# A change to a kernel

A Trainium2 kernel in raw Bass. Each change is traced through the code before it is run; then its result is given, and at the end why.

## The inputs

From the reference program:

~~~python
kernel_name = 'mk_gnn_ffn_d1_gnn_r8_933d51'
~~~

The reference program's inputs, by name, type and shape:

~~~text
x: float32 [1250, 512]
src: int32 [20000]
dst: int32 [20000]
L0_gnn_W_self: float32 [512, 512]
L0_gnn_W_neigh: float32 [512, 512]
L0_gnn_b: float32 [512]
L0_ffn_w_gate: float32 [1408, 512]
L0_ffn_w_up: float32 [1408, 512]
L0_ffn_w_down: float32 [512, 1408]
~~~

## The kernel

This version passes the check below. Parts that the changes do not touch are left out, as marked.

~~~python
from contextlib import ExitStack
import concourse.bass as bass
from concourse import mybir
F32 = mybir.dt.float32
F32R = mybir.dt.float32r
BF16 = mybir.dt.bfloat16
U16 = mybir.dt.uint16
I32 = mybir.dt.int32
ALU = mybir.AluOpType
ACT = mybir.ActivationFunctionType
P = 128
WIN = 40
# ... lines 13 to 15 left out
Q_EPS = 1e-5
SLOPE = 0.01
def gnn_ffn(nc, x, src, dst, w_self, w_neigh, bias, w_gate, w_up, w_down, out):
    N, D = x.shape
    E = src.shape[0]
    F = w_gate.shape[0]
    TP = 125
    NT = N // TP
    KD = D // P
    NF = F // P
    NC = -(-E // P)
    NCP = 160
    EPD = E // N
    STEP = P // EPD
    LEAD = (WIN - STEP) // 2
    NB = -(-N // WIN)
    assert (N, D, E, F) == (TP * NT, 512, EPD * N, 1408) and NC == 157 and WIN % STEP == 0
# ... lines 33 to 40 stand in the diff
    base = 17408
# ... lines 42 to 49 stand in the diff
    assert base <= 229368, base
    used = {"small": 0}
    def place(name, shape, dt, region, offset=0):
        return nc.alloc_sbuf_tensor_at(name, shape, dt, offset=at[region] + offset)
    def small(name, shape, dt):
        width = {F32: 4, F32R: 4, I32: 4, BF16: 2, U16: 2}[dt]
        for n in shape[1:]:
# ... lines 57 to 63 stand in the diff
    tq_d = place("tq_d", [P, KD, F], BF16, "tq_d")
# ... lines 65 to 75 stand in the diff
    assert RW == D and MAGS * RW * 4 <= HOT * NT * WIN * 2 + 96
    y_hi = place("y_hi", [TP, NT, D], F32R, "y")
    y_lo = place("y_lo", [TP, NT, D], F32R, "y", NT * D * 4)
# ... lines 79 to 85 stand in the diff
    h_lo = place("h_lo", [P, h_slots, CW], F32R, "y", h_slots * CW * 4)
    g_acc = place("g_acc", [P, 2, CW], F32, "y", 8 * CW * 4)
    u_acc = place("u_acc", [P, 2, CW], F32, "y", 10 * CW * 4)
    sg = place("sg", [P, 2, CW], F32, "y", 12 * CW * 4)
    hh = place("hh", [P, 2, CW], F32, "y", 14 * CW * 4)
    t_gu = place("t_gu", [P, 2, 2, D], F32R, "a")
    t_d = place("t_d", [P, 2, D], F32R, "a", 16 * D)
# ... lines 93 to 99 stand in the diff
    ones_r = small("ones_r", [P, 2], F32R)
    eps = small("eps", [P, 1], F32)
    iota = small("iota", [P, 512], U16)
    win0 = small("win0", [P, NCP], F32)
    dst_f = small("dst_f", [P, NCP], F32)
    src_hi = small("src_hi", [P, NCP], F32)
    src_lo = small("src_lo", [P, NCP], F32)
    key = small("key", [P, NCP], F32)
# ... lines 108 to 114 stand in the diff
    thr = small("thr", [P, 132], F32)
    bn = small("bn", [P, NT, 6], F32)
    mv = small("mv", [P, NT, 2], F32)
    sd = small("sd", [P, NT], F32)
    rs = small("rs", [P, NT], F32)
    rdeg = small("rdeg", [P, NT], F32)
# ... lines 121 to 123 left out
    mv1 = small("mv1", [P, NT, 2], F32)
    sd1 = small("sd1", [P, NT], F32)
    rs1 = small("rs1", [P, NT], F32)
# ... lines 127 to 133 stand in the diff
        bank = [ctx.enter_context(nc.psum_tensor(f"bank{i}", [P, 512], F32)) for i in range(8)]
        def bf(i):
            return bank[i][:, :].bitcast(BF16)
        def sem(name):
            return ctx.enter_context(nc.semaphore(name))
        const_done = sem("const_done")
# ... lines 140 to 142 left out
        w_neigh_in = sem("w_neigh_in")
        w_self_in = sem("w_self_in")
        bias_in = sem("bias_in")
        raw_in = [sem(f"raw_in{i}") for i in range(RAWS)]
        out_done = sem("out_done")
        prep = sem("prep")
# ... lines 149 to 156 left out
        y_ready = sem("y_ready")
        z_ready = sem("z_ready")
        yhi_done = sem("yhi_done")
        ylo_done = sem("ylo_done")
        z_out = sem("z_out")
        z_done = sem("z_done")
        src_wide = sem("src_wide")
        hot_made = sem("hot_made")
        hot_used = sem("hot_used")
        block_done = sem("block_done")
# ... lines 167 to 172 stand in the diff
        def chunks_in(slot):
            def upto(s):
# ... lines 175 to 184 left out
        loads = []
# ... lines 186 to 195 left out
        job_load = [(l, i) for l, (_, n) in enumerate(loads) for i in range(n)]
        JOBS = len(job_load)
        load_end = [sum(n for _, n in loads[:l + 1]) for l in range(len(loads))]
# ... lines 199 to 204 left out
        def raw_of(j):
            l, i = job_load[j]
            return raw[:, l % RAWS, i * P:(i + 1) * P]
# ... lines 208 to 214 stand in the diff
                return max(0, min(JOBS1, -(-JOBS1 * (s - lag + 1) // (SLOTS - 16))))
            return range(upto(slot - 1), upto(slot))
        GB, GC = 50, 32
        GK, GQ = N // GB, NCP // GC
        gen_hot = sem("gen_hot")
        gen_used = sem("gen_used")
        gen_out = sem("gen_out")
        gen_sum = sem("gen_sum")
        gen_taken = sem("gen_taken")
        deg_rows = sem("deg_rows")
        deg_row_out = sem("deg_row_out")
        deg_ready = sem("deg_ready")
        rdeg_done = sem("rdeg_done")
        n_ready = sem("n_ready")
        hsum = sem("hsum")
        leaky = sem("leaky")
        squares = sem("squares")
# ... lines 232 to 235 left out
        root1 = sem("root1")
        rstd1 = sem("rstd1")
# ... lines 238 to 249 stand in the diff
        NU = len(UNITS)
        assert NU == 3 * NF and CT[2][1] * TQ <= CW + CT[2][0] * TQ
        unit = {fc: u for u, fc in enumerate(UNITS)}
# ... lines 253 to 269 left out
        for n in range(NU + LAG):
# ... lines 271 to 275 left out
            for u in FINAL:
                if n == (u + LAG + 1 if u < NU - 3 else NU + LAG - 1):
                    for t in range(*CT[UNITS[u][1]]):
# ... lines 279 to 285 stand in the diff
                added[p] = len(added) + 1
        out_of = {t: v for v in FINAL for t in range(*CT[UNITS[v][1]])}
# ... lines 288 to 323 left out
        def nodes_of(u):
            a, b = CT[UNITS[u][1]]
            return slice(a * TQ, b * TQ)
# ... lines 327 to 417 stand in the diff
            def load_x(g):
                a, b = LN_GROUPS[g]
                rows = x[a * TP:b * TP, :].rearrange("(t p) d -> p t d", p=TP)
# ... lines 421 to 427 stand in the diff
                n = E // P - P
                sp.dma_start(e_i[0:n, 2 * i + 1, :], v[P * P:(P + n) * P].rearrange("(c e) -> c e", e=P)).then_inc(edges_in, 16)
# ... lines 430 to 436 stand in the diff
            for l, (w, n) in enumerate(loads):
                if l >= RAWS:
                    sp.wait_ge(ternary, load_end[l - RAWS])
                sp.dma_start(raw[:, l % RAWS, 0:n * P], w).then_inc(raw_in[l % RAWS], 16)
            for t, what in pieces:
                if what == "O":
                    if by_act(t, what):
                        sp.wait_ge(d_added, added[t, what])
# ... lines 445 to 450 left out
        def _(pool):
# ... lines 452 to 455 left out
            for m in (ident, ident_b):
                nc.gpsimd.affine_select(out=m[:], in_=m[:], compare_op=ALU.is_equal, fill=0.0, base=0,
                                        pattern=[[-1, P]], channel_multiplier=1).then_inc(const_done, 1)
            nc.gpsimd.iota(win0[:], pattern=[[STEP, NCP]], base=-LEAD, channel_multiplier=0,
                           allow_small_or_imprecise_dtypes=True).then_inc(const_done, 1)
            nc.gpsimd.iota(iota[:], pattern=[[1, 512]], base=0, channel_multiplier=0,
                           allow_small_or_imprecise_dtypes=True).then_inc(const_done, 1)
            nc.gpsimd.iota(blk0[:], pattern=[[GB, GK]], base=0, channel_multiplier=0,
# ... lines 464 to 489 stand in the diff
                    w = width(u)
                    pool.wait_ge(silu_done, u + 1)
# ... lines 492 to 494 left out
                    nc.gpsimd.tensor_tensor(hh[:, u % 2, 0:w], sg[:, u % 2, 0:w], u_acc[:, u % 2, 0:w], ALU.mult).then_inc(h_done, 1)
# ... lines 496 to 509 left out
        def _(act):
# ... lines 511 to 520 left out
            def batches_in(slot):
                cs = chunks_in(slot + 3)
                return [c // SB for c in cs if c % SB == 0]
            def abs_of(j):
                l, i = job_load[j]
                act.wait_ge(raw_in[l % RAWS], 16 * (l // RAWS + 1))
                if i == 0 and l >= MAGS:
                    act.wait_ge(ternary, load_end[l - MAGS])
# ... lines 529 to 535 stand in the diff
                    act.wait_ge(prep, 6)
                for b in batches_in(slot):
                    spread_src(b)
                if slot == 0:
# ... lines 540 to 542 left out
                    nc.scalar.activation(xnT[:, 0, 0:KD * TP], bank[3][:, 0:KD * TP], ACT.Copy).then_inc(xnT_done, 1)
# ... lines 544 to 546 left out
                if slot == 11:
                    layernorm_root(LN_GROUPS[3], stats, mv, sd, root)
# ... lines 549 to 557 stand in the diff
                if slot < SLOTS:
                    for j in jobs_in(slot, 6):
                        abs_of(j)
                    for k in blocks_ending(slot):
                        act.wait_ge(block_done, k + 1)
                        n = min(WIN, N - k * WIN)
                        nc.scalar.activation(
# ... lines 565 to 573 stand in the diff
            def normalize1(t):
                act.wait_ge(rstd1, 2 * t + 2)
                if t >= 2:
                    act.wait_ge(x1n_T, t - 1)
                nc.scalar.activation(xn[0:TP, t % 2, :], x_sb[:, t, :], ACT.Identity, bias=shift[0:TP, t:t + 1],
# ... lines 579 to 585 stand in the diff
            def ternary_out(f, down):
                act.wait_ge(t_ready, turn_T["T", f, down] + 1)
                if f >= 2:
                    act.wait_ge(piece_ready, index[last_of[f - 2], "D0" if down else "U3"] + 1)
                if not down:
                    nc.scalar.activation(t_gu[:, f % 2, :, :].rearrange("p a d -> p (a d)"), bf(7)[:, 0:2 * D],
                                         ACT.Sign).then_inc(t_done, 1)
                else:
                    nc.scalar.activation(t_d[:, f % 2, :], bf(7)[:, 0:D], ACT.Sign).then_inc(t_done, 1)
            for n in range(NT):
                if n == NT - 1:
                    act.wait_ge(n_ready, NT)
                    ternary_out(0, 0)
                act.wait_ge(leaky, n + 1)
                if n >= 1:
                    act.wait_ge(squares, n)
                nc.scalar.activation(bank[3][0:TP, :], z[:, n, :], ACT.Square, accum_out=ss[0:TP, n:n + 1]).then_inc(squares, 1)
                act.wait_ge(squares, n + 1)
# ... lines 604 to 609 left out
                else:
                    if n >= 3:
# ... lines 612 to 619 stand in the diff
                nc.scalar.activation(to, bank_of(u, what)[:, 0:width(u)], ACT.Copy, scale=nscale[:, j:j + 1]).then_inc(act_took, 1)
# ... lines 621 to 674 left out
        def _(dve):
            steps = [0]
            def link(ins):
                steps[0] += 1
                ins.then_inc(prep, 1)
                dve.wait_ge(prep, steps[0])
# ... lines 681 to 692 left out
            def reciprocals(i):
                a, b = LN_GROUPS[i]
                dve.wait_ge(root, i + 1)
# ... lines 696 to 705 stand in the diff
            reciprocals(0)
            normalize(0)
            dve.wait_ge(edges_in, 96)
            nc.vector.tensor_copy(e_f[:], e_i[:]).then_inc(prep, 1)
# ... lines 710 to 723 left out
            link(nc.vector.scalar_tensor_tensor(out=tmp[:], in0=key[:], scalar=1.0, in1=win0[:], op0=ALU.add, op1=ALU.mult))
            link(nc.vector.tensor_scalar(key[:], tmp[:], 1.0, None, ALU.subtract))
# ... lines 726 to 734 stand in the diff
                    statistics(LN_GROUPS[2])
# ... lines 736 to 749 left out
                if slot < SLOTS:
                    for c in chunks_in(slot + 1):
# ... lines 752 to 756 left out
                        if c >= HOT:
                            dve.wait_ge(hot_used, c - HOT + 1)
                        nc.vector.tensor_scalar(hot_dst[:, c % HOT, :], iota[:, 0:NT * WIN], key[:, c:c + 1], None,
# ... lines 760 to 777 stand in the diff
                nc.vector.scalar_tensor_tensor(out=z[:, t, :], in0=z[:, t, :], scalar=SLOPE, in1=z[:, t, :],
                                               op0=ALU.mult, op1=ALU.max).then_inc(leaky, 1)
            def residual(t, between=None):
# ... lines 781 to 783 left out
                nc.vector.reciprocal(inv[0:TP, t:t + 1], nrm[0:TP, t:t + 1]).then_inc(inv_done, 1)
# ... lines 785 to 793 left out
            def shift1(t):
                dve.wait_ge(root1, t + 1)
                nc.vector.reciprocal(rs1[0:TP, t:t + 1], sd1[0:TP, t:t + 1]).then_inc(rstd1, 1)
                dve.wait_ge(rstd1, 2 * t + 1)
                nc.vector.scalar_tensor_tensor(out=shift[0:TP, t:t + 1], in0=mv1[0:TP, t, 0:1], scalar=-1.0, in1=rs1[0:TP, t:t + 1],
                                               op0=ALU.mult, op1=ALU.mult).then_inc(rstd1, 1)
            def x1_low(t):
                dve.wait_ge(xhi_done, t + 1)
                nc.vector.tensor_tensor(x1_lo[:, t, 0:KD * TQ], x1_bank(t)[:, 0:KD * TQ],
                                        x1_hi[:, t, :, :].rearrange("p k s -> p (k s)").bitcast(F32),
                                        ALU.subtract).then_inc(xlo_done, 1)
            for n in range(NT):
                neighbour_sum(n)
                if n >= 1:
                    residual(n - 1, between=n)
                else:
                    leak(n)
                if n >= 2:
                    shift1(n - 2)
                if n >= 4:
# ... lines 814 to 819 stand in the diff
                w, k, j = width(u), int(what[1]), job_of(u, what)
                to = {"G": g_acc[:, u % 2, 0:w], "U": u_acc[:, u % 2, 0:w], "D": acc[:, k, nodes_of(u)]}[what[0]]
                dve.wait_ge(piece_ready, index[u, what] + 1)
# ... lines 823 to 840 left out
            for n in range(NU + LAG):
# ... lines 842 to 862 left out
                for t, what in pieces:
                    if what == "O" and n == turn_of[t, what] and not by_act(t, what):
                        dve.wait_ge(piece_ready, index[t, what] + 1)
                        nc.vector.tensor_tensor(x_sb[:, t, :], bank_of(t, what)[0:TP, :], x_sb[:, t, :],
                                                ALU.add).then_inc(dve_took, 1)
        @block.tensor
        def _(pe):
            def transpose_xn(t, ready, to, done, n=TP):
                pe.wait_ge(ready, t + 1)
# ... lines 872 to 877 stand in the diff
                for k, d0, w0, n in parts:
                    if c == first_chunk[k] and k >= 3:
                        pe.wait_ge(block_out, k - 2)
                    last = nc.tensor.matmul(
# ... lines 882 to 884 left out
                        start=c == first_chunk[k], stop=c == last_chunk[k], skip_group_check=True)
                    if c == last_chunk[k]:
# ... lines 887 to 893 stand in the diff
                if i == 0:
                    pe.wait_ge(xnT_done, t + 1)
# ... lines 896 to 906 stand in the diff
                    pe.wait_ge(prep, 2)
                    for e, (rows, col) in enumerate(((P, 0), (32, P), (P, NCP), (32, NCP + P))):
                        last = nc.tensor.transpose(bank[5][:, col:col + rows], e_f[0:rows, e, :], ident[0:rows, 0:rows])
                    last.then_inc(edges_T, 1)
                if slot == 5:
# ... lines 912 to 928 stand in the diff
                            last = nc.tensor.transpose(bf(7)[:, a * D + k * P:a * D + (k + 1) * P],
                                                       tq_gu[:, a * NF + f, k * P:(k + 1) * P], ident_b[:])
                else:
# ... lines 932 to 966 stand in the diff
                if through7[i - 1][0] == "T":
                    pe.wait_ge(t_done, turn_T[through7[i - 1]] + 1)
                else:
                    pe.wait_ge(xlo_done, through7[i - 1][1] + 1)
# ... lines 971 to 974 left out
            for i, (u, what) in enumerate(pieces):
                if i >= len(RING):
# ... lines 977 to 984 stand in the diff
                    for o in range(1, KD):
                        if by_act(v, f"D{o}"):
                            pe.wait_ge(d_added, added[v, f"D{o}"])
                    for k in range(KD):
                        last = nc.tensor.transpose(bank_of(u, what)[0:TP, k * P:(k + 1) * P], acc[:, k, u * TQ:u * TQ + TP], ident[:])
                    last.then_inc(piece_ready, 1)
# ... lines 991 to 1032 left out
~~~

## The check

Each version is built for the chip and then run in the instruction-level simulator with its race detector on. The run must end, and the outputs must be finite and agree with the reference within bounds. A version can fail by a data race, a semaphore race, a deadlock, NaN or inf, wrong values, a read of memory that it has not written, or a refusal by the build. The simulator fills memory that was never written with NaN and refuses most reads of bytes that still belong to an earlier tile.

## Change 1, to the kernel above

~~~diff
--- before.py
+++ after.py
@@ -33,8 +33,9 @@
     HOT = 5
     RW = 4 * P
     RAWS = 4
-    ROW = [(0, 418), (418, 416), (834, 416)]
-    ROW_BANK = [2, 3, 1]
+    DEG = [(0, 3), (3, 6), (6, NT)]
+    DEG_SLOT = [36, 57]
+    DEG_COL = 500
     TQ = 126
     CT = [(0, 3), (3, 6), (6, NT)]
     CW = 512
@@ -42,8 +43,8 @@
     at = {}
     for name, size in (
         ("x", NT * D * 4), ("tq_gu", 2 * NF * D * 2), ("tq_d", KD * F * 2), ("xz", NT * D * 4), ("raw", RAWS * RW * 4),
-        ("w", KD * 2 * D * 4), ("hot", HOT * NT * WIN * 2 + 96), ("y", 2 * NT * D * 4), ("a", NT * N * 4),
-        ("xn", 2 * D * 4), ("small", 12288),
+        ("w_n", KD * D * 4), ("hot", HOT * NT * WIN * 2 + 96), ("w_s", KD * D * 4), ("y", 2 * NT * D * 4), ("a", NT * N * 4),
+        ("xn", 2 * D * 4), ("small", 13184),
     ):
         at[name] = base
         base += -(-size // 32) * 32
@@ -57,7 +58,7 @@
             width *= n
         o = used["small"]
         used["small"] = o + -(-width // 32) * 32
-        assert used["small"] <= 12288, 0
+        assert used["small"] <= 13184, 0
         return place(name, shape, dt, "small", o)
     x_sb = place("x_sb", [TP, NT, D], F32, "x")
     tq_gu = place("tq_gu", [P, 2 * NF, D], BF16, "tq_gu")
@@ -65,11 +66,11 @@
     xnT = place("xnT", [P, NT, D], F32, "xz")
     z = place("z", [TP, NT, D], F32, "xz")
     raw = place("raw", [P, RAWS, RW], F32, "raw")
-    w_sb = place("w_sb", [P, KD, 2 * D], F32, "w")
+    w_n = place("w_n", [P, KD, D], F32, "w_n")
+    w_s = place("w_s", [P, KD, D], F32, "w_s")
     hot_dst = place("hot_dst", [P, HOT, NT * WIN], BF16, "hot")
     SB, SBS = 8, 3
     hot_src = place("hot_src", [P, SBS, SB, P], BF16, "tq_d")
-    deg_row = place("deg_row", [2, N], F32, "w")
     MAGS = 2
     mag_early = place("mag_early", [P, MAGS, RW], F32, "y", (2 * NT - MAGS) * D * 4)
     mag_late = place("mag_late", [P, MAGS, RW], F32, "hot")
@@ -79,7 +80,7 @@
     a_t = place("a_t", [TP, NT, N], F32R, "a")
     e_i = place("e_i", [P, 4, P], I32, "a")
     e_f = place("e_f", [P, 4, P], F32, "a", 4 * P * 4)
-    x1_hi = place("x1_hi", [P, NT, KD, TQ], F32R, "w")
+    x1_hi = place("x1_hi", [P, NT, KD, TQ], F32R, "w_n")
     x1_lo = place("x1_lo", [P, NT, KD * P], F32R, "xz")
     h_slots = 4
     h_hi = place("h_hi", [P, h_slots, CW], F32R, "y")
@@ -93,7 +94,8 @@
     acc = place("acc", [P, KD, NT * TQ], F32, "a", 24 * D)
     d_one = place("d_one", [P, 3, 2, CW], F32, "a", 32512)
     assert 24 * D + KD * NT * TQ * 4 <= 32512 and 32512 + 6 * CW * 4 <= NT * N * 4
-    assert 16 * CW * 4 <= at["a"] - at["y"] and NT * KD * TQ * 4 <= at["y"] - at["w"]
+    assert 16 * CW * 4 <= at["a"] - at["y"] and NT * KD * TQ * 4 <= at["y"] - at["w_n"]
+    assert 4 * KD * TQ * 4 <= at["hot"] - at["w_n"] and 6 * KD * TQ * 4 <= at["w_s"] - at["w_n"]
     ident = small("ident", [P, P], F32)
     ident_b = small("ident_b", [P, P], BF16)
     ones = small("ones", [P, P], F32)
@@ -108,7 +110,6 @@
     tmp = small("tmp", [P, NCP], F32)
     inside = small("inside", [P, 1], F32)
     flag = small("flag", [P, 1], I32)
-    good = small("good", [P, 1], F32)
     bias_b = small("bias_b", [P, D], F32)
     absum = small("absum", [P, 132], F32)
     nscale = small("nscale", [P, 132], F32)
@@ -127,7 +128,7 @@
     shift = small("shift", [P, NT], F32)
     hot_gen = place("hot_gen", [P, NT * 50], BF16, "hot")
     src_gen = place("src_gen", [P, P], BF16, "hot", 1024)
-    deg_sum = small("deg_sum", [P, NT], F32)
+    deg_row = small("deg_row", [2, DEG_COL], F32)
     blk0 = small("blk0", [P, 25], F32)
     xn = place("xn", [TQ, 2, D], F32, "xn")
     with ExitStack() as ctx:
@@ -167,6 +168,7 @@
         block_out = sem("block_out")
         abs_done = sem("abs_done")
         scales = sem("scales")
+        nscales = sem("nscales")
         ternary = sem("ternary")
         SLOTS = 8 * NT
         FIRST = 6
@@ -208,7 +210,10 @@
         def mag_of(j):
             l, i = job_load[j]
             return (mag_early if l < LOADS1 else mag_late)[:, l % MAGS, i * P:(i + 1) * P]
-        LOADS1 = 2 * NF + 3
+        Z1 = list(range(0, NT, 2))
+        Z2 = list(range(1, NT, 2))
+        z_place = {t: i for i, t in enumerate(Z1 + Z2)}
+        LOADS1 = 15
         JOBS1 = load_end[LOADS1 - 1]
         def jobs_in(slot, lag):
             def upto(s):
@@ -238,12 +243,12 @@
         normed1 = sem("normed1")
         x1n_T = sem("x1n_T")
         def x1_bank(t):
-            return bank[4 + t % 2 if t < 7 else 7]
+            return bank[t % 2 if t < 7 else 7]
         xhi_done = sem("xhi_done")
         xlo_done = sem("xlo_done")
         NL = len(loads) - LOADS1
         def down_jobs(n):
-            lo, hi = (LOADS1 + max(0, min(NL, 3 * i // 2)) for i in (n, n + 1))
+            lo, hi = (LOADS1 + max(0, min(NL, 3 * i + (i > 0))) for i in (n, n + 1))
             return range(load_end[lo - 1], load_end[hi - 1])
         UNITS = [(0, 0), (0, 1), (1, 0), (1, 1), (0, 2), (1, 2)]
         UNITS += [(f, c) for f in range(2, NF - 2) for c in range(3)] + [(f, c) for c in (2, 0, 1) for f in (NF - 2, NF - 1)]
@@ -279,7 +284,7 @@
                         pieces.append((t, "O"))
                         turn_of[t, "O"] = n
         index = {p: i for i, p in enumerate(pieces)}
-        RING = [2, 6, 0, 1, 5, 3, 4]
+        RING = [2, 6, 1, 0, 4, 3, 5]
         added = {}
         for p in pieces:
             if by_act(*p) and (p[1] == "O" or p[1][0] == "D" and UNITS[p[0]][0]):
@@ -327,91 +332,80 @@
         def job_of(u, what):
             f, k = UNITS[u][0], int(what[1])
             return {"G": KD * f + k, "U": KD * (NF + f) + k, "D": 2 * KD * NF + down_order.index((k, f))}[what[0]]
-        def general_dve(dve):
-            any_outside = dve.value_load(flag[0:1, 0:1])
+        def general_dve(dve, any_outside):
             with dve.If(any_outside):
                 dve.wait_ge(block_out, NB)
                 dve.wait_ge(hot_used, NC - 1)
                 dve.sem_inc(gen_out, 1)
-                dve.sem_inc(gen_taken, 1)
-                for sweep in range(2):
+                with dve.Fori(0, GK) as k:
                     with dve.Fori(0, GQ) as q:
-                        with dve.Fori(0, GK) as k:
-                            cs = bass.ds(q * GC, GC)
-                            dve.drain()
-                            dve.wait_ge(gen_sum, 1 + (sweep * GQ + q) * NT)
-                            nc.vector.tensor_scalar(tmp[:, 0:GC], dst_f[:, cs], blk0[:, bass.ds(k, 1)], None, ALU.subtract)
-                            dve.drain()
-                            nc.vector.tensor_scalar(win0[:, 0:GC], tmp[:, 0:GC], 0.0, None, ALU.is_ge)
-                            dve.drain()
-                            nc.vector.scalar_tensor_tensor(out=win0[:, 0:GC], in0=tmp[:, 0:GC], scalar=float(GB - 1),
-                                                           in1=win0[:, 0:GC], op0=ALU.is_le, op1=ALU.mult)
-                            nc.vector.scalar_tensor_tensor(out=key[:, 0:GC], in0=src_hi[:, cs], scalar=float(GB),
-                                                           in1=tmp[:, 0:GC], op0=ALU.mult, op1=ALU.add)
-                            dve.drain()
-                            nc.vector.scalar_tensor_tensor(out=tmp[:, 0:GC], in0=key[:, 0:GC], scalar=1.0, in1=win0[:, 0:GC],
-                                                           op0=ALU.add, op1=ALU.mult)
-                            dve.drain()
-                            nc.vector.tensor_scalar(key[:, 0:GC], tmp[:, 0:GC], 1.0, None, ALU.subtract)
-                            dve.drain()
-                            nc.vector.tensor_copy(tmp[:, 0:GC], src_lo[:, cs])
-                            dve.drain()
-                            done = ((sweep * GQ + q) * GK + k) * GC
-                            for j in range(GC):
-                                dve.wait_ge(gen_used, 1 + done + j)
-                                nc.vector.tensor_scalar(src_gen[:, 0:TP], iota[:, 0:TP], tmp[:, j:j + 1], None, ALU.is_equal)
-                                nc.vector.tensor_scalar(hot_gen[:, 0:NT * GB], iota[:, 0:NT * GB], key[:, j:j + 1], None,
-                                                        ALU.is_equal).then_inc(gen_hot, 1)
-                            dve.wait_ge(gen_used, 1 + done + GC)
-                            for s in range(NT):
-                                last = nc.vector.tensor_scalar(a_t[:, s, bass.ds(k * GB, GB)], bank[7][0:TP, s * GB:(s + 1) * GB],
-                                                               1.0, None, ALU.mult)
-                            last.then_inc(gen_out, 1)
-                        for t in range(NT):
-                            dve.wait_ge(gen_sum, 1 + (sweep * GQ + q) * NT + t + 1)
-                            if sweep == 0:
-                                nc.vector.tensor_copy(tmp[0:TP, 0:1], bank[6][0:TP, 0:1])
-                                dve.drain()
-                                nc.vector.tensor_tensor(deg_sum[0:TP, t:t + 1], deg_sum[0:TP, t:t + 1], tmp[0:TP, 0:1],
-                                                        ALU.add).then_inc(gen_taken, 1)
-                            else:
-                                nc.vector.scalar_tensor_tensor(out=z[:, t, :], in0=bank[6][0:TP, :], scalar=deg_sum[0:TP, t:t + 1],
-                                                               in1=z[:, t, :], op0=ALU.mult, op1=ALU.add).then_inc(gen_taken, 1)
-                    if sweep == 0:
+                        cs = bass.ds(q * GC, GC)
                         dve.drain()
-                        nc.vector.tensor_scalar(rdeg[0:TP, :], deg_sum[0:TP, :], 1.0, None, ALU.max)
+                        nc.vector.tensor_scalar(tmp[:, 0:GC], dst_f[:, cs], blk0[:, bass.ds(k, 1)], None, ALU.subtract)
                         dve.drain()
-                        nc.vector.reciprocal(deg_sum[0:TP, :], rdeg[0:TP, :])
+                        nc.vector.tensor_scalar(win0[:, 0:GC], tmp[:, 0:GC], 0.0, None, ALU.is_ge)
                         dve.drain()
-        def general_pe(pe):
-            any_outside = pe.value_load(flag[0:1, 0:1])
+                        nc.vector.scalar_tensor_tensor(out=win0[:, 0:GC], in0=tmp[:, 0:GC], scalar=float(GB - 1),
+                                                       in1=win0[:, 0:GC], op0=ALU.is_le, op1=ALU.mult)
+                        nc.vector.scalar_tensor_tensor(out=key[:, 0:GC], in0=src_hi[:, cs], scalar=float(GB),
+                                                       in1=tmp[:, 0:GC], op0=ALU.mult, op1=ALU.add)
+                        dve.drain()
+                        nc.vector.scalar_tensor_tensor(out=tmp[:, 0:GC], in0=key[:, 0:GC], scalar=1.0, in1=win0[:, 0:GC],
+                                                       op0=ALU.add, op1=ALU.mult)
+                        dve.drain()
+                        nc.vector.tensor_scalar(key[:, 0:GC], tmp[:, 0:GC], 1.0, None, ALU.subtract)
+                        dve.drain()
+                        nc.vector.tensor_copy(tmp[:, 0:GC], src_lo[:, cs])
+                        dve.drain()
+                        done = (k * GQ + q) * GC
+                        for j in range(GC):
+                            dve.wait_ge(gen_used, 1 + done + j)
+                            nc.vector.tensor_scalar(src_gen[:, 0:TP], iota[:, 0:TP], tmp[:, j:j + 1], None, ALU.is_equal)
+                            nc.vector.tensor_scalar(hot_gen[:, 0:NT * GB], iota[:, 0:NT * GB], key[:, j:j + 1], None,
+                                                    ALU.is_equal).then_inc(gen_hot, 1)
+                    dve.wait_ge(gen_used, 1 + (k + 1) * (GQ * GC))
+                    for s in range(NT):
+                        last = nc.vector.tensor_scalar(a_t[:, s, bass.ds(k * GB, GB)], bank[7][0:TP, s * GB:(s + 1) * GB],
+                                                       1.0, None, ALU.mult)
+                    last.then_inc(gen_out, 1)
+                for c, (a, b) in enumerate(DEG[:2]):
+                    dve.wait_ge(gen_sum, c + 1)
+                    nc.vector.tensor_copy(deg_row[:, 0:(b - a) * TP], bank[7][0:2, 0:(b - a) * TP]).then_inc(gen_taken, 1)
+                dve.wait_ge(gen_sum, 3)
+        def degree_row(c):
+            a, b = DEG[c]
+            n = (b - a) * TP + (b - a) % 2
+            for s in range(NT):
+                last = nc.tensor.matmul(bank[7][0:2, 0:n], ones_r[0:TP, :], a_t[:, s, a * TP:a * TP + n],
+                                        start=s == 0, stop=s == NT - 1)
+            return last
+        def degree_columns(c):
+            a, b = DEG[c]
+            for t in range(a, b):
+                last = nc.tensor.matmul(bank[7][0:TP, DEG_COL + t:DEG_COL + t + 1], deg_row[0:1, (t - a) * TP:(t - a + 1) * TP],
+                                        ones[0:1, 0:1], start=True, stop=True, skip_group_check=True)
+            return last
+        def general_pe(pe, any_outside):
             with pe.If(any_outside):
-                pe.wait_ge(z_done, NT)
-                pe.wait_ge(ylo_done, NT)
+                pe.wait_ge(deg_row_out, 2)
                 pe.sem_inc(gen_used, 1)
-                pe.sem_inc(gen_sum, 1)
-                for sweep in range(2):
-                    with pe.Fori(0, GQ) as q:
-                        with pe.Fori(0, GK) as k:
-                            done = ((sweep * GQ + q) * GK + k) * GC
-                            pe.wait_ge(gen_out, 1 + (sweep * GQ + q) * GK + k)
-                            for j in range(GC):
-                                pe.wait_ge(gen_hot, done + j + 1)
-                                nc.tensor.matmul(bank[7][0:TP, 0:NT * GB], src_gen[:, 0:TP], hot_gen[:, 0:NT * GB],
-                                                 start=j == 0, stop=j == GC - 1).then_inc(gen_used, 1)
-                        pe.wait_ge(gen_out, 1 + (sweep * GQ + q + 1) * GK)
-                        for t in range(NT):
-                            pe.wait_ge(gen_taken, 1 + (sweep * GQ + q) * NT + t)
-                            if sweep == 0:
-                                for s in range(NT):
-                                    last = nc.tensor.matmul(bank[6][0:TP, 0:2], a_t[:, s, t * TP:(t + 1) * TP], ones_r[0:TP, :],
-                                                            start=s == 0, stop=s == NT - 1)
-                            else:
-                                for s in range(NT):
-                                    for y in (y_hi, y_lo):
-                                        last = nc.tensor.matmul(bank[6][0:TP, :], a_t[:, s, t * TP:(t + 1) * TP], y[:, s, :],
-                                                                start=s == 0 and y is y_hi, stop=s == NT - 1 and y is y_lo)
-                            last.then_inc(gen_sum, 1)
+                with pe.Fori(0, GK) as k:
+                    pe.wait_ge(gen_out, 1 + k)
+                    for j in range(GC):
+                        pe.wait_ge(gen_hot, k * (GQ * GC) + j + 1)
+                        nc.tensor.matmul(bank[7][0:TP, 0:NT * GB], src_gen[:, 0:TP], hot_gen[:, 0:NT * GB],
+                                         start=j == 0, stop=False, skip_group_check=True).then_inc(gen_used, 1)
+                    with pe.Fori(1, GQ) as q:
+                        for j in range(GC):
+                            pe.wait_ge(gen_hot, (k * GQ + q) * GC + j + 1)
+                            nc.tensor.matmul(bank[7][0:TP, 0:NT * GB], src_gen[:, 0:TP], hot_gen[:, 0:NT * GB],
+                                             start=False, stop=False, skip_group_check=True).then_inc(gen_used, 1)
+                pe.wait_ge(gen_out, 1 + GK)
+                for c in range(2):
+                    degree_row(c).then_inc(gen_sum, 1)
+                    pe.wait_ge(gen_taken, c + 1)
+                    last = degree_columns(c)
+                last.then_inc(gen_sum, 1)
         block = ctx.enter_context(nc.Block())
         @block.sync
         def _(sp):
@@ -421,7 +415,7 @@
                 sp.dma_start(x_sb[0:112, a:b, :], rows[0:112]).then_inc(x_in[g], 16)
                 sp.dma_start(x_sb[112:TP, a:b, :], rows[112:TP]).then_inc(x_in[g], 16)
             load_x(0)
-            sp.dma_start(w_sb[:, :, 0:D], w_neigh.rearrange("(k p) n -> p k n", p=P)).then_inc(w_neigh_in, 16)
+            sp.dma_start(w_n[:], w_neigh.rearrange("(k p) n -> p k n", p=P)).then_inc(w_neigh_in, 16)
             sp.wait_ge(const_done, 1)
             for i, v in enumerate((src, dst)):
                 sp.dma_start(e_i[:, 2 * i, :], v[0:P * P].rearrange("(c e) -> c e", e=P)).then_inc(edges_in, 16)
@@ -430,7 +424,7 @@
                 sp.dma_start(e_i[n:n + 1, 2 * i + 1, 0:E - (P + n) * P],
                              v[(P + n) * P:E].rearrange("(c e) -> c e", c=1)).then_inc(edges_in, 16)
             load_x(1)
-            sp.dma_start(w_sb[:, :, D:2 * D], w_self.rearrange("(k p) n -> p k n", p=P)).then_inc(w_self_in, 16)
+            sp.dma_start(w_s[:], w_self.rearrange("(k p) n -> p k n", p=P)).then_inc(w_self_in, 16)
             load_x(2)
             load_x(3)
             sp.dma_start(bias_b[:, :], bias.rearrange("(a n) -> a n", a=1).to_broadcast([P, D])).then_inc(bias_in, 16)
@@ -464,26 +458,26 @@
                            allow_small_or_imprecise_dtypes=True).then_inc(const_done, 1)
             nc.gpsimd.memset(ones[:], 1.0).then_inc(const_done, 1)
             nc.gpsimd.memset(eps[:], LN_EPS).then_inc(const_done, 1)
-            nc.gpsimd.memset(deg_sum[:], 0.0).then_inc(const_done, 1)
             nc.gpsimd.memset(xn[:], 0.0).then_inc(const_done, 1)
             def scales_of(l):
                 js = slice(load_end[l] - loads[l][1], load_end[l])
                 pool.wait_ge(abs_done, load_end[l])
                 nc.gpsimd.tensor_scalar(thr[:, js], absum[:, js], 0.5 / P, 0.5 * Q_EPS, ALU.mult, ALU.add).then_inc(scales, 1)
-                nc.gpsimd.tensor_scalar(nscale[:, js], absum[:, js], 1.0 / P, Q_EPS, ALU.mult, ALU.add).then_inc(scales, 1)
-            for slot in range(SLOTS + 8):
-                t, i = divmod(slot, 8)
-                for j in jobs_in(slot, 7):
+            def add_bias(t):
+                pool.wait_ge(z_out, z_place[t] + 1)
+                nc.gpsimd.tensor_tensor(z[:, t, :], z[:, t, :], bias_b[0:TP, :], ALU.add).then_inc(z_done, 1)
+            for l in range(LOADS1):
+                scales_of(l)
+            pool.wait_ge(bias_in, 16)
+            add_bias(0)
+            for n in range(NT):
+                for j in down_jobs(n):
                     l, g = job_load[j]
                     if g == loads[l][1] - 1:
                         scales_of(l)
-                if i == 4 and 1 <= t <= NT:
-                    if t == 1:
-                        pool.wait_ge(bias_in, 16)
-                    pool.wait_ge(z_out, t)
-                    nc.gpsimd.tensor_tensor(z[:, t - 1, :], z[:, t - 1, :], bias_b[0:TP, :], ALU.add).then_inc(z_done, 1)
-            for l in range(LOADS1, len(loads)):
-                scales_of(l)
+                if n + 1 < NT:
+                    add_bias(n + 1)
+            nc.gpsimd.tensor_scalar(nscale[:, 0:JOBS], absum[:, 0:JOBS], 1.0 / P, Q_EPS, ALU.mult, ALU.add).then_inc(nscales, 1)
             for n in range(NU + LAG):
                 if 1 <= n < NU:
                     u = n - 1
@@ -529,7 +523,14 @@
                 if j == JOBS1:
                     act.wait_ge(rdeg_done, 1)
                 nc.scalar.activation(mag_of(j), raw_of(j), ACT.Abs, accum_out=absum[:, j:j + 1]).then_inc(abs_done, 1)
-            act.wait_ge(const_done, 12)
+            def z_from_bank(t):
+                act.wait_ge(z_ready, z_place[t] + 1)
+                nc.scalar.activation(z[:, t, :], bank[6][0:TP, :], ACT.Copy).then_inc(z_out, 1)
+            def degree_out(c):
+                n = (DEG[c][1] - DEG[c][0]) * TP
+                act.wait_ge(deg_rows, c + 1)
+                nc.scalar.activation(deg_row[:, 0:n], bank[7][0:2, 0:n], ACT.Copy).then_inc(deg_row_out, 1)
+            act.wait_ge(const_done, 11)
             for slot in range(SLOTS + 8):
                 t, i = divmod(slot, 8)
                 if slot == FIRST - 3:
@@ -549,9 +550,8 @@
                 if i == 1 and 1 <= t <= NT:
                     act.wait_ge(y_ready, t)
                     nc.scalar.activation(y_hi[:, t - 1, :], bank[4 + (t - 1) % 2][0:TP, :], ACT.Copy).then_inc(yhi_done, 1)
-                if i == 2 and 1 <= t <= NT:
-                    act.wait_ge(z_ready, t)
-                    nc.scalar.activation(z[:, t - 1, :], bank[6 + (t - 1) % 2][0:TP, :], ACT.Copy).then_inc(z_out, 1)
+                if i == 2 and t - 1 in Z1:
+                    z_from_bank(t - 1)
                 if i == 5 and t + 1 < NT:
                     act.wait_ge(xn_T, t + 2)
                     nc.scalar.activation(xnT[:, t + 1, 0:KD * TP], bank[3][:, 0:KD * TP], ACT.Copy).then_inc(xnT_done, 1)
@@ -565,9 +565,8 @@
                             a_t[:, :, k * WIN:k * WIN + n],
                             bank[k % 3][0:TP, 0:NT * WIN].rearrange("p (s d) -> p s d", d=WIN)[:, :, 0:n],
                             ACT.Copy).then_inc(block_out, 1)
-            for c, (s0, n) in enumerate(ROW):
-                act.wait_ge(deg_rows, c + 1)
-                nc.scalar.activation(deg_row[:, s0:s0 + n], bank[ROW_BANK[c]][0:2, 0:n], ACT.Copy).then_inc(deg_row_out, 1)
+                    if slot - 1 in DEG_SLOT:
+                        degree_out(DEG_SLOT.index(slot - 1))
             def root_of(t):
                 act.wait_ge(stats1, t + 1)
                 nc.scalar.activation(sd1[0:TP, t:t + 1], mv1[0:TP, t:t + 1, 1], ACT.Sqrt, bias=eps[0:TP, :]).then_inc(root1, 1)
@@ -579,7 +578,7 @@
                                      scale=rs1[0:TP, t:t + 1]).then_inc(normed1, 1)
             def x1_high(t):
                 act.wait_ge(x1n_T, t + 1)
-                if t == 8:
+                if t == 4:
                     act.wait_ge(ternary, JOBS)
                 nc.scalar.activation(x1_hi[:, t, :, :].rearrange("p k s -> p (k s)"), x1_bank(t)[:, 0:KD * TQ],
                                      ACT.Copy).then_inc(xhi_done, 1)
@@ -612,8 +611,13 @@
                         x1_high(n - 3)
                     if n >= 2:
                         normalize1(n - 2)
+                if n < len(Z2):
+                    z_from_bank(Z2[n])
+                if n == 0:
+                    degree_out(2)
                 for j in down_jobs(n):
                     abs_of(j)
+            act.wait_ge(nscales, 1)
             def take(u, what, to):
                 act.wait_ge(piece_ready, index[u, what] + 1)
                 j = job_of(u, what)
@@ -696,10 +700,10 @@
                 nc.vector.reciprocal(rs[0:TP, a:b], sd[0:TP, a:b]).then_inc(rstd, 1)
                 dve.wait_ge(rstd, i + 1)
             def ternary_of(j):
-                dve.wait_ge(scales, 2 * job_load[j][0] + 2)
+                dve.wait_ge(scales, job_load[j][0] + 1)
                 nc.vector.scalar_tensor_tensor(out=tq_of(j), in0=mag_of(j), scalar=thr[:, j:j + 1], in1=raw_of(j),
                                                op0=ALU.is_gt, op1=ALU.mult).then_inc(ternary, 1)
-            dve.wait_ge(const_done, 12)
+            dve.wait_ge(const_done, 11)
             nc.vector.tensor_copy(ones_r[:], ones[:, 0:2]).then_inc(prep, 1)
             steps[0] += 1
             statistics(LN_GROUPS[0])
@@ -726,9 +730,8 @@
             reciprocals(1)
             normalize(1)
             dve.wait_ge(edges_T, 2)
-            nc.vector.tensor_scalar(good[:], bank[5][:, 2 * NCP:2 * NCP + 1], float(E), None, ALU.is_equal).then_inc(prep, 1)
-            nc.vector.tensor_scalar(flag[:], bank[5][:, 2 * NCP:2 * NCP + 1], float(E), None, ALU.is_lt).then_inc(prep, 1)
-            steps[0] += 2
+            link(nc.vector.tensor_scalar(flag[:], bank[5][:, 2 * NCP:2 * NCP + 1], float(E), None, ALU.is_lt))
+            any_outside = dve.value_load(flag[0:1, 0:1])
             for slot in range(SLOTS + 8):
                 t, i = divmod(slot, 8)
                 if slot == 5:
@@ -760,18 +763,18 @@
                                                 ALU.is_equal).then_inc(hot_made, 1)
                 for j in jobs_in(slot, 10):
                     ternary_of(j)
-            general_dve(dve)
-            dve.wait_ge(deg_ready, 1)
-            nc.vector.tensor_scalar(rdeg[0:TP, :], bank[2][0:TP, 0:NT], 1.0, None, ALU.max).then_inc(rdeg_done, 1)
-            dve.wait_ge(rdeg_done, 1)
-            nc.vector.reciprocal(rs[0:TP, :], rdeg[0:TP, :]).then_inc(rdeg_done, 1)
-            dve.wait_ge(rdeg_done, 2)
-            nc.vector.tensor_scalar(rdeg[0:TP, :], rs[0:TP, :], good[0:TP, :], None, ALU.mult).then_inc(rdeg_done, 1)
-            dve.wait_ge(rdeg_done, 3)
+            general_dve(dve, any_outside)
+            def inverse_degrees(a, b, columns, step):
+                dve.wait_ge(deg_ready, columns)
+                nc.vector.tensor_scalar(rs[0:TP, a:b], bank[7][0:TP, DEG_COL + a:DEG_COL + b], 1.0, None, ALU.max).then_inc(rdeg_done, 1)
+                dve.wait_ge(rdeg_done, step + 1)
+                nc.vector.reciprocal(rdeg[0:TP, a:b], rs[0:TP, a:b]).then_inc(rdeg_done, 1)
+                dve.wait_ge(rdeg_done, step + 2)
+            inverse_degrees(0, DEG[1][1], 2, 0)
             def neighbour_sum(t):
                 dve.wait_ge(n_ready, t + 1)
                 dve.wait_ge(z_done, t + 1)
-                nc.vector.scalar_tensor_tensor(out=z[:, t, :], in0=bank[t % 2][0:TP, :], scalar=rdeg[0:TP, t:t + 1],
+                nc.vector.scalar_tensor_tensor(out=z[:, t, :], in0=bank[4 + t % 2][0:TP, :], scalar=rdeg[0:TP, t:t + 1],
                                                in1=z[:, t, :], op0=ALU.mult, op1=ALU.add).then_inc(hsum, 1)
             def leak(t):
                 dve.wait_ge(hsum, t + 1)
@@ -814,6 +817,9 @@
                     x1_low(n - 4)
                 for j in down_jobs(n - 1):
                     ternary_of(j)
+                if n == 2:
+                    inverse_degrees(DEG[2][0], DEG[2][1], 3, 2)
+            dve.wait_ge(nscales, 1)
             shift1(NT - 2)
             x1_low(6)
             def take(u, what):
@@ -872,6 +878,11 @@
                 for k in range(KD):
                     last = nc.tensor.transpose(to[:, k * n:(k + 1) * n], xn[0:n, t % 2, k * P:(k + 1) * P], ident[0:n, 0:n])
                 last.then_inc(done, 1)
+            def own_product(t, k):
+                last = nc.tensor.matmul(bank[6][0:TP, :], xnT[:, t, k * TP:(k + 1) * TP], w_s[:, k, :],
+                                        start=k == 0, stop=k == KD - 1)
+                if k == KD - 1:
+                    last.then_inc(z_ready, 1)
             def add_chunk(c):
                 pe.wait_ge(hot_made, c + 1)
                 parts = window(c)
@@ -887,7 +898,7 @@
                         last.then_inc(block_done, 1)
                     elif (k, d0, w0, n) == parts[-1]:
                         last.then_inc(hot_used, 1)
-            pe.wait_ge(const_done, 12)
+            pe.wait_ge(const_done, 11)
             transpose_xn(0, normed, bank[3], xn_T)
             for slot in range(SLOTS):
                 t, i = divmod(slot, 8)
@@ -896,11 +907,12 @@
                     if t == 0:
                         pe.wait_ge(w_neigh_in, 16)
                     if t == 1:
-                        pe.wait_ge(prep, 14)
+                        pe.wait_ge(prep, 13)
+                        any_outside = pe.value_load(flag[0:1, 0:1])
                     if t >= 2:
                         pe.wait_ge(ylo_done, t - 1)
-                if i == 4 and t >= 2:
-                    pe.wait_ge(z_out, t - 1)
+                if i == 4 and t in Z1 and t:
+                    pe.wait_ge(z_out, z_place[t])
                 if slot == 4:
                     pe.wait_ge(w_self_in, 16)
                 if slot == 1:
@@ -912,17 +924,27 @@
                     pe.wait_ge(prep, 9)
                     nc.tensor.matmul(bank[5][:, 2 * NCP:2 * NCP + 1], ones[:], inside[:], start=True, stop=True).then_inc(edges_T, 1)
                 k, half = i % 4, i // 4
-                to = bank[(6 if half else 4) + t % 2]
-                last = nc.tensor.matmul(to[0:TP, :], xnT[:, t, k * TP:(k + 1) * TP], w_sb[:, k, half * D:(half + 1) * D],
-                                        start=k == 0, stop=k == KD - 1)
-                if k == KD - 1:
-                    last.then_inc(z_ready if half else y_ready, 1)
+                if half == 0:
+                    last = nc.tensor.matmul(bank[4 + t % 2][0:TP, :], xnT[:, t, k * TP:(k + 1) * TP], w_n[:, k, :],
+                                            start=k == 0, stop=k == KD - 1)
+                    if k == KD - 1:
+                        last.then_inc(y_ready, 1)
+                elif t in Z1:
+                    own_product(t, k)
                 if i == 4 and t + 1 < NT:
                     transpose_xn(t + 1, normed, bank[3], xn_T)
                 for c in chunks_in(slot):
                     add_chunk(c)
+                if slot in DEG_SLOT:
+                    c = DEG_SLOT.index(slot)
+                    pe.wait_ge(block_out, -(-DEG[c][1] * TP // WIN))
+                    degree_row(c).then_inc(deg_rows, 1)
+                if slot - 3 in DEG_SLOT:
+                    c = DEG_SLOT.index(slot - 3)
+                    pe.wait_ge(deg_row_out, c + 1)
+                    degree_columns(c).then_inc(deg_ready, 1)
             def ternary_in(f, down):
-                pe.wait_ge(ternary, JOBS if down else JOBS1)
+                pe.wait_ge(ternary, JOBS if down else 2 * NF * KD)
                 if not down:
                     for a in range(2):
                         for k in range(KD):
@@ -932,35 +954,37 @@
                     for o in range(KD):
                         last = nc.tensor.transpose(bf(7)[:, o * P:(o + 1) * P], tq_d[:, o, f * P:(f + 1) * P], ident_b[:])
                 last.then_inc(t_ready, 1)
-            general_pe(pe)
-            pe.wait_ge(prep, 1)
-            for c, (s0, n) in enumerate(ROW):
-                pe.wait_ge(block_out, NB if c == len(ROW) - 1 else max(-(-(s0 + n) // WIN), NB - 2))
-                for s in range(NT):
-                    last = nc.tensor.matmul(bank[ROW_BANK[c]][0:2, 0:n], ones_r[0:TP, :], a_t[:, s, s0:s0 + n],
-                                            start=s == 0, stop=s == NT - 1)
-                last.then_inc(deg_rows, 1)
-            pe.wait_ge(ylo_done, NT)
+            general_pe(pe, any_outside)
             for n in range(NT):
+                pe.wait_ge(block_out, min(NB, -(-(n + 1) * TP // WIN)))
                 if n >= 2:
                     pe.wait_ge(hsum, n - 1)
-                if n == 1:
-                    pe.wait_ge(deg_row_out, len(ROW))
-                    for t in range(NT):
-                        last = nc.tensor.matmul(bank[2][0:TP, t:t + 1], deg_row[0:1, t * TP:(t + 1) * TP], ones[0:1, 0:1],
-                                                start=True, stop=True, skip_group_check=True)
-                    last.then_inc(deg_ready, 1)
                 for s in range(NT):
+                    if n == 0:
+                        pe.wait_ge(ylo_done, s + 1)
                     for y in (y_hi, y_lo):
-                        last = nc.tensor.matmul(bank[n % 2][0:TP, :], a_t[:, s, n * TP:(n + 1) * TP], y[:, s, :],
+                        last = nc.tensor.matmul(bank[4 + n % 2][0:TP, :], a_t[:, s, n * TP:(n + 1) * TP], y[:, s, :],
                                                 start=s == 0 and y is y_hi, stop=s == NT - 1 and y is y_lo)
                 last.then_inc(n_ready, 1)
+                if n < len(Z2):
+                    t = Z2[n]
+                    pe.wait_ge(z_out, z_place[t])
+                    for k in range(KD):
+                        own_product(t, k)
+                if n == 0:
+                    pe.wait_ge(block_out, NB)
+                    pe.wait_ge(rdeg_done, 1)
+                    degree_row(2).then_inc(deg_rows, 1)
+                if n == 1:
+                    pe.wait_ge(deg_row_out, 3)
+                    degree_columns(2).then_inc(deg_ready, 1)
                 if 3 <= n:
                     t = n - 3
                     if t >= 2:
                         pe.wait_ge(xlo_done, t - 1)
                     transpose_xn(t, normed1, x1_bank(t), x1n_T, TQ)
                 if n == NT - 2:
+                    pe.wait_ge(rdeg_done, 4)
                     ternary_in(0, 0)
             def through_bank7(e):
                 i = through7.index(e)
@@ -977,8 +1001,8 @@
                     old = pieces[i - len(RING)]
                     pe.wait_ge(took_sem(*old), took[old])
                 else:
-                    pe.wait_ge(*{2: (rdeg_done, 1), 6: (z_out, NT), 0: (hsum, NT - 1), 1: (hsum, NT), 5: (xlo_done, 6),
-                                 3: (squares, NT), 4: (xlo_done, 7)}[RING[i]])
+                    pe.wait_ge(*{2: (block_out, NB), 6: (z_out, NT), 0: (xlo_done, 7), 1: (xlo_done, 6), 4: (hsum, NT - 1),
+                                 3: (squares, NT), 5: (hsum, NT)}[RING[i]])
                 if what == "O":
                     v = out_of[u]
                     pe.wait_ge(dve_took, took[v, "D0"])
~~~

### Trace

1. Hunks in order.
   - Constants: ROW and ROW_BANK give way to DEG, DEG_SLOT, DEG_COL.
   - Layout: "w" splits into w_n and w_s around "hot"; small grows to 13184; deg_row moves to small; x1_hi starts at w_n; good and deg_sum go.
   - Semaphores: nscales is added. Z1, Z2 and z_place are added, LOADS1 falls from 25 to 15, and ternary count 2*NF*KD is used.
   - x1_bank becomes banks 0, 1, 7; down_jobs takes 4 loads and then 3 per step; RING is reordered.
   - The general path is rewritten to rebuild a_t; degree_row and degree_columns use bank 7.
   - SP: weights go to w_n and w_s.
   - Pool: scales gets one increment per load, and add_bias is interleaved with down_jobs.
   - ACT: z_from_bank and degree_out are added; x1_high waits at t == 4.
   - DVE: flag goes through link, inverse_degrees is added, neighbour_sum reads banks 4 and 5.
   - PE: own_product on bank 6, odd tiles deferred, waits renumbered.

2. Space. NT=10, N=1250. 17408 + 20480 + 22528 + 11264 + 20480 + 8192 = 100352. Adding w_n 8192, hot 4096, w_s 8192, y 40960, a 50016, xn 4096 and small 13184 gives 229088, under the asserted 229368. x1_hi needs 20160 bytes of the 20480 before "y". Tile 4 spans 8064 to 10080 and enters "hot" at 8192, hence its wait for JOBS. Tile 6 enters w_s at n=9, after the last own product. The layout fits.

3. Counts. One memset with const_done leaves, and all three waits fall from 12 to 11. One prep increment leaves and PE waits 13 instead of 14. The link waits for flag before DVE's value_load, and PE's value_load follows prep 13. These agree.

4. Does degree_row read a_t columns that are not yet copied? c=0 has n=376 and waits for 10 blocks, or 400 columns. c=1 reads 375..750 and waits for 19 blocks, or 760 columns. c=2 waits NB. Each range is covered.

5. Bank 7. The row occupies columns 0..499 and the degrees 500..509. A later start=True clears bits and leaves data, as the Trainium skill's PSUM page states, so the earlier degree columns survive. ACT's read is ordered by deg_rows and deg_row_out; DVE's first read is followed by rdeg_done 1 before degree_row(2), and ternary_in waits for rdeg_done 4. No overlapping access appears.

6. z over xnT. Even tiles are produced in the slots, odd ones at PE n=0..4. `z_from_bank` writes z[:, t] only after z_ready z_place[t]+1, when xnT[:, t] has been read for both products. For t=1, PE waits z_out 5, given by tile 8 at ACT slot 74. Then z_ready 6 lets ACT give z_out 6 during its n=0. This chain runs.

7. Hot region. mag_late starts on ACT after ACT has waited for every block_done, so PE's hot_dst reads are finished. The additional rdeg_done wait also passes: deg_ready 2 comes at PE slot 60 and DVE then gives rdeg_done 1.

8. The new down_jobs. n=0: i=0 gives 0 and i=1 gives 3+1=4, so loads 15, 16, 17, 18. n=1 gives 19..21. n=-1 gives max(0, -3)=0 to 0, which is empty. The old schedule gave one load at n=0 and two at n=1.
   - ACT at n=0, after z_from_bank(1) and degree_out(2), runs abs_of over loads 15..18. The line `if i == 0 and l >= MAGS: act.wait_ge(ternary, load_end[l - MAGS])` has MAGS still 2. Loads 15 and 16 wait for ternary up to loads 13 and 14, which DVE does in its slots. Load 17 waits ternary >= load_end[15].

9. Who performs ternary on load 15? jobs_in is capped at JOBS1 = load_end[14], so the slots stop at load 14. In DVE's later loop the call is `for j in down_jobs(n - 1): ternary_of(j)`. At n=0 that is empty; at n=1 it covers loads 15..18. Before reaching it in n=1, DVE must pass `neighbour_sum(n)`, whose line is `dve.wait_ge(z_done, t + 1)`, here z_done >= 2.

10. Who gives z_done 2? Only Pool's add_bias increments it. Pool runs `add_bias(0)`, giving 1. In n=0 it runs `for j in down_jobs(n)` with scales_of(15), (16), (17), (18), and only afterwards `add_bias(n + 1)`, that is add_bias(1). scales_of(17) begins with `pool.wait_ge(abs_done, load_end[17])`.

11. Can another event break the ring?
   - Pool stands at abs_done load_end[17], for ACT's abs of load 17.
   - ACT stands at ternary load_end[15], for DVE's ternary of load 15.
   - DVE stands at z_done 2 inside neighbour_sum(1), for Pool's add_bias(1).
   - Each awaited instruction sits behind its engine's blocked wait in program order. Raw slots do not help: RAWS is 4, so loads 15..18 fit, and SP's own wait for ternary first goes unmet at load 19.
   - Could ternary already reach load_end[15] by another count? It rises one per ternary_of, and the printed calls give exactly JOBS1 by then. No printed line adds another.
   - In the old code Pool finished add_bias for all tiles before the late scales and steps held at most two loads, so this ring did not exist.

12. Remaining places. The general path is inside If and, where the flag is 0, does not run; the ring stands with either flag value. RING waits and the nscales wait come later than the ring.

13. Weighing: layout, bank 7 and the z order close by their waits. The ring of Pool, ACT and DVE at load 17 closes on every schedule, in the first trip of the neighbour loop, before any output is stored. No race was found earlier. The forecast is that the run stops with these three engines waiting, and PE and SP behind them.

Verdict before the run: it deadlocks (chance of passing: 4 in 100).

### Result

The version deadlocked.

~~~text
DeadlockException: Deadlock detected!
simulate(): machine quiescent with 53 timeline(s) still parked — deadlock:
  core 0 I-1040: parked on SemWait { wait: SyncWait { sync_type: semaphore, id: 137, ant_name: Some("ternary"), wait_mode: sem_ge_imm, wait_value: Some(64), wait_reg: None }, receive_overhead_ns: 8 }
  core 0 I-169: parked on SemWait { wait: SyncWait { sync_type: semaphore, id: 137, ant_name: Some("ternary"), wait_mode: sem_ge_imm, wait_value: Some(64), wait_reg: None }, receive_overhead_ns: 0 }
  core 0 I-281: parked on SemWait { wait: SyncWait { sync_type: semaphore, id: 134, ant_name: Some("abs_done"), wait_mode: sem_ge_imm, wait_value: Some(72), wait_reg: None }, receive_overhead_ns: 35 }
  core 0 I-2894: parked on SemWait { wait: SyncWait { sync_type: semaphore, id: 128, ant_name: Some("z_done"), wait_mode: sem_ge_imm, wait_value: Some(2), wait_reg: None }, receive_overhead_ns: 7 }
[cut]
~~~

## Trying a fix

Steps 9 to 11 found this ring: `ternary` 64 is load_end[15], `abs_done` 72 load_end[17], `z_done` 2 add_bias(1); the rest is cut. DVE's `ternary_of` needs nothing from `neighbour_sum(1)`, so running it first frees ACT, then Pool, without shrinking `down_jobs`.

~~~diff
--- before.py
+++ after.py
@@ -807,4 +807,6 @@
                                         ALU.subtract).then_inc(xlo_done, 1)
             for n in range(NT):
+                for j in down_jobs(n - 1):
+                    ternary_of(j)
                 neighbour_sum(n)
                 if n >= 1:
@@ -816,6 +818,4 @@
                 if n >= 4:
                     x1_low(n - 4)
-                for j in down_jobs(n - 1):
-                    ternary_of(j)
                 if n == 2:
                     inverse_degrees(DEG[2][0], DEG[2][1], 3, 2)
~~~

At the head of step n, `ternary_of` needs only `abs_of` and `scales_of` from step n - 1. Loads 15 and 16 then release loads 17 and 18, Pool reaches add_bias(1), and `z_done` 2 follows. Counts and buffers stay the same. The risk lies in left-out ACT lines, likely `root_of(n - 1)`: a wait there for a later DVE step would close a new ring. A race or wrong value hidden by the early stop is also possible. Chance of passing: 77 in 100.

The patched version passed the check.

The pass confirms that moving `ternary_of(j)` ahead of `neighbour_sum(n)` opens the ring; the patched version was not run on a chip. It cures the fault: the buffer wait in `abs_of` stays, and the batches of four and three loads are kept. It gives up DVE's freedom to run `neighbour_sum(n)` before the previous step's ternaries. Calling `add_bias(n + 1)` before Pool's `scales_of` calls is another place, not tried.

## Why change 1 failed

The code decides the case: each engine issues in program order, so a wait also holds back everything behind it on that engine. Before the change, a step of at most two loads fitted `MAGS` = 2, and a load waited only for ternaries of earlier steps.

A chip would hang too (not run). The Trainium skill's page on debugging hangs names unsatisfiable semaphore waits as a cause, and this ring holds under any timing.

The trace in hindsight. The verdict before the run was right. Steps 8 to 11 decided it.

Step 13 is false where it places the ring "in the first trip of the neighbour loop". ACT and Pool stop at n = 0, but DVE stops in its second trip, n = 1, as step 9 itself found.

Step 7's "waited for every block_done" rests partly on the left-out `blocks_ending`. The pass of the patched version is consistent with steps 2 to 7, whose layout, bank and degree lines the patch leaves as they were.

To carry over. When work is moved or batched between engines that share a ring of MAGS buffers, list each engine's program order for the first trips. Check, in every trip, that the release of the buffer of load l - MAGS does not stand behind a wait whose producer is queued, directly or through other engines, after work that needs load l.
